# A change to a kernel

A Trainium2 kernel in raw Bass. Each change is traced through the code before it is run; then its result is given, and at the end why.

## The inputs

From the reference program:

~~~python
kernel_name = 'mk_flamingo_gated_d1_seqx_r8_4f330a'
~~~

The reference program's inputs, by name, type and shape:

~~~text
x: float32 [4, 256, 256]
ctx_1024: float32 [4, 64, 128]
mask_BxS2_bf1: bool [4, 64]
g_xattn: float32 [1]
g_ffn: float32 [1]
L0_xattn_Wq: float32 [256, 2048]
L0_xattn_Wk: float32 [128, 1024]
L0_xattn_Wv: float32 [128, 1024]
L0_xattn_Wo: float32 [2048, 256]
L0_ffn_gate_w: float32 [4, 256]
L0_ffn_w1: float32 [4, 512, 256]
L0_ffn_w3: float32 [4, 512, 256]
L0_ffn_w2: float32 [4, 256, 512]
L0_ffn_sw1: float32 [256, 256]
L0_ffn_sw3: float32 [256, 256]
L0_ffn_sw2: float32 [256, 256]
~~~

## The kernel

This version passes the check below. Parts that the changes do not touch are left out, as marked.

~~~python
import math
from contextlib import ExitStack
import concourse.bass as bass
from concourse import mybir
F32 = mybir.dt.float32
F32R = mybir.dt.float32r
BF16 = mybir.dt.bfloat16
I32 = mybir.dt.int32
U32 = mybir.dt.uint32
U8 = mybir.dt.uint8
ALU = mybir.AluOpType
ACT = mybir.ActivationFunctionType
AX = mybir.AxisListType
P = 128
NB, T, D = 4, 256, 256
S, DV = 64, 128
NH, NG, HD = 16, 8, 128
KD = D // P
NT = NB * T // P
TPB = T // P
NE, H, HS = 4, 512, 256
JE, JS = H // P, HS // P
NM = JS + NE * JE
SW = NH * S
# ... lines 25 to 31 stand in the diff
RS = 4
SCALE = float(HD) ** -0.5
EPS = 1e-5
MASKED = 1e30
HALVES = [(0, 4), (4, 8)]
GROUPS = [(0, 4), (4, 8)]
FIRST = (2 * 4 * P - NE * (P - 1) + P - 1) // P
# ... lines 39 to 41 left out
    eng.wait_ge(sem, n)
def build(nc, x, ctxT_kv0, mask, gates, kvq, wo, gwT, ffn, ident_c, before_c, out):
    with ExitStack() as ctx:
        def sb(name, shape, dt=F32):
# ... lines 46 to 55 stand in the diff
        PT_hi = sb("PT_hi", [P, NG, P], F32R)
        PT_lo = sb("PT_lo", [P, NG, P], F32R)
        w_hi = sb("w_hi", [P, JS, FFC], F32R)
        w_lo = sb("w_lo", [P, JS, FFC], F32R)
        raw = sb("raw", [P, RS, FFC])
        probs = sb("probs", [P, TPB, SW])
        xn0 = sb("xn0", [P, TPB, D])
        xn2 = sb("xn2", [P, 2, D])
        ident = sb("ident", [P, P])
# ... lines 65 to 70 stand in the diff
        gates_sb = sb("gates_sb", [P, 2])
        tg = sb("tg", [P, 2])
        gw_sb = sb("gw_sb", [P, KD * NE])
        gw = sb("gw", [P, KD, 2 * NE], F32R)
# ... lines 75 to 85 left out
        mhalf = sb("mhalf", [P, NT])
        euler = sb("euler", [P, NT * NE])
        mx = sb("mx", [P, TPB, NH])
        den = sb("den", [P, TPB, NH])
        rcp = sb("rcp", [P, TPB, NH])
        logits = sb("logits", [P, NT, NE])
        lmax = sb("lmax", [P, NT])
        lsub = sb("lsub", [P, NT, NE])
        lexp = sb("lexp", [P, NT, NE])
# ... lines 95 to 107 left out
        hit = sb("hit", [P, NT * NE, NJ], BF16)
        val = sb("val", [P, NT * NE, 5], BF16)
        iota_j = sb("iota_j", [P, P])
        iota_i = sb("iota_i", [P, NBLK])
# ... lines 112 to 123 left out
        warm = sb("warm", [P, 1])
        past = sb("past", [P, NBLK, NE])
        pskip = sb("pskip", [P, NBLK, NE])
        csum = sb("csum", [P, NBLK])
        col = sb("col", [P, NBLK], I32)
        exp_of = sb("exp_of", [P, NBLK], I32)
        tok_tab = sb("tok_tab", [P, NCOL], U32)
# ... lines 131 to 156 stand in the diff
        raw_wo = probs[:, 0, :].rearrange("p (s n) -> p s n", s=2)
        VT = probs[:, 1, 0:2 * NB * S].rearrange("p (s n) -> p s n", s=2)
        ctx_kv0 = probs[:, 1, 2 * NB * S:2 * NB * S + NB * S + 2 * HD]
        ctx_sb = ctx_kv0[:, 0:NB * S]
# ... lines 161 to 164 left out
        x2d = nc.dram_tensor("x2d", (NT * P, D), F32, kind="Internal").ap()
# ... lines 166 to 169 left out
        sh_ps, sd_ps = bankQ[:, 0, 0:HS], bankQ[:, 1, 0:D]
        turn_ps = bankS[:, 0, :]
        y_acc = bankS[:, 1, 0:D]
        pv_acc = [{NT - 3: bankP[:, 0, 0:D], NT - 2: bankP[:, 1, 0:D]}.get(n, y_acc) for n in range(NT)]
# ... lines 174 to 176 left out
        tab_ps = bankR[:, 1, 128:128 + NE * 5 * NJ].rearrange("p (e v j) -> p e v j", e=NE, v=5)
# ... lines 178 to 193 left out
        sc_ps, mx_ok, sub_ok, exp_ok = sem("sc_ps"), sem("mx_ok"), sem("sub_ok"), sem("exp_ok")
        den_ok, rcp_ok, p_ok = sem("den_ok"), sem("rcp_ok"), sem("p_ok")
        pt_ps, pt_hi, pt_lo = sem("pt_ps"), sem("pt_hi"), sem("pt_lo")
        pv_ps, x1_ok, st2, mv2_ok = sem("pv_ps"), sem("x1_ok"), sem("st2"), sem("mv2_ok")
# ... lines 198 to 202 left out
        lsub_ok, lexp_ok, keep_ok, place_done = sem("lsub_ok"), sem("lexp_ok"), sem("keep_ok"), sem("place_done")
        lists, route, spot_ok, sel_ok, comb_ok, wpart = sem("lists"), sem("route"), sem("spot_ok"), sem("sel_ok"), sem("comb_ok"), sem("wpart")
# ... lines 205 to 211 left out
        u_ps, h_silu, h_gate, h_ps, h_hi, h_lo, y_ps, y_ok, y_add = [sem(n) for n in (
            "u_ps", "h_silu", "h_gate", "h_ps", "h_hi", "h_lo", "y_ps", "y_ok", "y_add")]
# ... lines 214 to 217 left out
        def by_head(ap):
            return ap.rearrange("p (h s) -> p h s", s=S)
        def xtile(n):
            return x_sb[:, bass.ds(n * D, D)]
# ... lines 222 to 225 left out
        def _(sp):
# ... lines 227 to 233 left out
            def load_ffn(m):
                if m >= RS:
                    sp.wait_ge(wf_lo, m - RS + 1)
                s = (m + 2) % RS
                sp.dma_start(raw[:, s, :], ffn[m]).then_inc(ffn_ld[s], 16)
            def store_x2(n):
                sp.wait_ge(xn2_ok, n + 1)
                sp.dma_start(x2d[cols(n), :], xn2[:, n % 2, :]).then_inc(x2_st[n % 2], 16)
# ... lines 242 to 252 left out
            sp.dma_start(x_sb[:, :].rearrange("p (t d) -> p t d", d=D), x.rearrange("(t p) d -> p t d", p=P)).then_inc(x_ld, 16)
# ... lines 254 to 260 left out
            load_ffn(0)
            load_ffn(1)
            sp.wait_ge(wq_lo, NG)
# ... lines 264 to 274 stand in the diff
                sp.dma_start(out[cols(n), :], xtile(n)).then_inc(base_st, 16)
            sp.wait_ge(base_st, 16 * NT)
            sp.wait_ge(y_add, 16 * NBLK)
        @block.tensor
        def _(pe):
            def keys_values(g, s, n):
                if isinstance(g, int) and g == 0:
                    pe.wait_ge(ctx_ld, 16)
                    w = ctx_kv0[:, NB * S:]
# ... lines 284 to 287 left out
                pe.matmul(bankP[:, s, 0:NB * S], w[:, 0:HD], ctx_sb[:, :], start=True, stop=True)
                pe.matmul(bankP[:, s, NB * S:], w[:, HD:], ctx_sb[:, :], start=True, stop=True).then_inc(kv_ps, 1)
            def query_side(g, s):
                pe.wait_ge(kv_sb, g + 1)
                pe.wait_ge(wq_lo, g + 1)
                for hh in range(2):
                    wait(pe, a_lo, (g - 1) * 2 + hh + 1)
                    for k in range(KD):
                        c = hh * D + k * P
                        mm = split3(pe, bankQ[:, hh, k * D:(k + 1) * D], w_hi[:, s, c:c + P], w_lo[:, s, c:c + P],
                                    KT_hi[:, s, :], KT_lo[:, s, :], True, True)
                    mm.then_inc(a_ps, 1)
            def output_side(g, s, n):
                pe.wait_ge(wo_ld[s], (n + 1) * 16)
                for pair in range(2):
                    wait(pe, vo_lo, (g - 1) * 2 + pair + 1)
                    for r in range(2):
                        b = pair * 2 + r
                        for hh in range(2):
                            mm = pe.matmul(bankR[hh * S:(hh + 1) * S, pair, r * D:(r + 1) * D], VT[:, s, b * S:(b + 1) * S],
                                           raw_wo[:, s, hh * D:(hh + 1) * D], start=True, stop=True)
# ... lines 309 to 317 left out
            def turn_x(b):
                pe.wait_ge(xn_ok, (b + 1) * TPB)
                wait(pe, xt_lo, b)
                for par in range(TPB):
                    for k in range(KD):
                        c = (par * KD + k) * P
                        mm = pe.transpose(turn_ps[:, c:c + P], xn0[:, par, k * P:(k + 1) * P], ident[:, :])
                mm.then_inc(xt_ps, 1)
            def scores_half(n, hf):
                b = n // TPB
                acc = scores_ps[n % 2][:, hf, :]
                pe.matmul(acc, onerow[:, :], bias[:, b * S:(b + 1) * S].unsqueeze(1).to_broadcast([P, NH // 2, S]),
                          start=True, stop=False)
                for k in range(KD):
                    mm = split3(pe, acc, xT_hi[:, k, cols(n)], xT_lo[:, k, cols(n)],
                                A_hi[:, k, b, hf * 512:(hf + 1) * 512], A_lo[:, k, b, hf * 512:(hf + 1) * 512],
                                False, k == KD - 1)
                return mm
            def scores(n):
                pe.wait_ge(xt_lo, n // TPB + 1)
                wait(pe, sub_ok, n - 1)
                scores_half(n, 0)
                scores_half(n, 1).then_inc(sc_ps, 1)
# ... lines 341 to 347 left out
            def attend(n, q):
# ... lines 349 to 353 left out
                for g in range(q * NG // 2, (q + 1) * NG // 2):
                    mm = split3(pe, pv_acc[n], PT_hi[:, g, :], PT_lo[:, g, :], VO_hi[:, n // TPB, g, :], VO_lo[:, n // TPB, g, :],
                                g == 0, g == NG - 1)
                if q == 1:
                    mm.then_inc(pv_ps, 1)
# ... lines 359 to 365 left out
            def turn_x2(n):
                pe.wait_ge(xn2_ok, n + 1)
                wait(pe, lg_rd, n)
                for k in range(KD):
                    mm = pe.transpose(turn_ps[:, k * P:(k + 1) * P], xn2[:, n % 2, k * P:(k + 1) * P], ident[:, :])
                mm.then_inc(x2_ps, 1)
            def gate_logits(n):
                pe.wait_ge(x2_lo, n + 1)
                for k in range(KD):
                    for i, half in enumerate((xT_hi, xT_lo)):
                        mm = pe.matmul(turn_ps[:, 0:2 * NE], half[:, k, cols(n)], gw[:, k, :], start=k + i == 0, stop=k + i == KD)
# ... lines 377 to 450 left out
            def up_block(i, e):
# ... lines 452 to 455 left out
                for mat in range(2):
                    for k in range(KD):
                        o = (mat * KD + k) * P
                        mm = split3(pe, up_ps[i % 2][:, mat, :], gT_hi[:, i % 2, k * P:(k + 1) * P], gT_lo[:, i % 2, k * P:(k + 1) * P],
                                    hi[:, :, o:o + P], lo[:, :, o:o + P], k == 0, k == KD - 1)
                    mm.then_inc(u_ps, 1)
            def turn_hidden(i):
                pe.wait_ge(h_gate, i + 1)
                wait(pe, h_lo, i)
                for j in range(JE):
                    mm = pe.transpose(hid_ps[:, j * P:(j + 1) * P], hid_f[:, i % 2, j * P:(j + 1) * P], ident[:, :])
                mm.then_inc(h_ps, 1)
            def down_block(i, e):
                pe.wait_ge(h_lo, i + 1)
                wait(pe, y_ok, i)
                hi = e_hi[:, bass.ds(e, 1), :].rearrange("p a (j c) -> p (a j) c", c=FFC)
                lo = e_lo[:, bass.ds(e, 1), :].rearrange("p a (j c) -> p (a j) c", c=FFC)
                for j in range(JE):
                    o = slice(j * P, (j + 1) * P)
                    mm = split3(pe, y_acc, hT_hi[:, i % 2, o], hT_lo[:, i % 2, o], hi[:, j, UPC:FFC], lo[:, j, UPC:FFC],
                                j == 0, j == JE - 1)
                mm.then_inc(y_ps, 1)
# ... lines 478 to 495 left out
            scores_half(0, 1).then_inc(sc_ps, 1)
# ... lines 497 to 561 left out
            for i in range(NBLK):
                if i + 1 < NBLK:
                    turn_block(i + 1)
# ... lines 565 to 582 stand in the diff
            def split_wq(g, s, n):
                act.wait_ge(kvq_ld[s], (n + 1) * 16)
                wait(act, a_ps, (g - 1) * 2)
                act.copy(w_hi[:, s, 0:2 * D], raw_kvq[:, s, 2 * HD:KVQ]).then_inc(wq_hi, 1)
            def split_k(g, s):
                act.wait_ge(kv_ps, g + 1)
                act.copy(KT_hi[:, s, :], bankP[:, s, 0:NB * S]).then_inc(k_hi, 1)
            def evict_query_side(g):
                for hh in range(2):
                    act.wait_ge(a_ps, g * 2 + hh + 1)
                    act.copy(A_hi[:, :, :, bass.ds(g * 2 * S + hh * S, S)],
                             bankQ[:, hh, :].rearrange("p (k b s) -> p k b s", k=KD, b=NB)).then_inc(a_hi, 1)
            def evict_output_side(g):
                for pair in range(2):
                    act.wait_ge(vo_ps, g * 2 + pair + 1)
                    act.copy(VO_hi[:, pair * 2:pair * 2 + 2, bass.ds(g, 1), :].rearrange("p b a n -> p b (a n)"),
# ... lines 599 to 609 left out
            def normal_x(b):
                wait(act, xt_ps, b)
                for n in range(b * TPB, (b + 1) * TPB):
                    act.activation(xn0[:, n % TPB, :], xtile(n), ACT.Identity, bias=mrneg[:, n:n + 1],
                                   scale=rstd[:, n:n + 1]).then_inc(xn_ok, 1)
            def split_x(b):
                act.wait_ge(xt_ps, b + 1)
                act.copy(xT_hi[:, :, b * TPB * P:(b + 1) * TPB * P].rearrange("p k (t n) -> p t k n", n=P),
                         turn_ps.rearrange("p (t k n) -> p t k n", t=TPB, k=KD)).then_inc(xt_hi, 1)
            def exponent(n):
                act.wait_ge(sub_ok, n + 1)
                act.activation(probs[:, n % 2, :], probs[:, n % 2, :], ACT.Exp, scale=SCALE).then_inc(exp_ok, 1)
# ... lines 622 to 631 left out
            def split_x2(n):
                act.wait_ge(x2_ps, n + 1)
                act.copy(xT_hi[:, :, cols(n)], turn_ps[:, 0:D].rearrange("p (k n) -> p k n", k=KD)).then_inc(x2_hi, 1)
            def split_w(m):
                s = (m + 2) % RS
                act.wait_ge(ffn_ld[s], (m // RS + 1) * 16)
                if m < JS:
                    act.wait_ge(a_ps, 2 * NG)
# ... lines 640 to 646 stand in the diff
                act.wait_ge(s_up, n + 1)
                wait(act, s_ps, n - 1)
                act.activation(s_hid[:, n % 2, :], su_ps[n % 2][:, 0:HS], ACT.Silu).then_inc(s_silu, 1)
            def shared_split(n):
                act.wait_ge(s_ps, n + 1)
                wait(act, s_dn, n - 1)
                act.copy(sT_hi[:, n % 2, :], sh_ps).then_inc(s_hi, 1)
            def shared_out(n):
                act.wait_ge(s_dn, n + 1)
                wait(act, xf_ok, n - 1)
                act.activation(s_y[:, n % 2, :], sd_ps, ACT.Copy, scale=tg[:, 1:2]).then_inc(s_out, 1)
            def split_block(i):
                act.wait_ge(g_ps, i + 1)
                wait(act, u_ps, 2 * (i - 1))
                act.copy(gT_hi[:, i % 2, :], turn_ps[:, 0:D]).then_inc(g_hi, 1)
            def silu_block(i):
                act.wait_ge(u_ps, 2 * i + 1)
                wait(act, h_ps, i - 1)
                act.activation(hid_f[:, i % 2, :], up_ps[i % 2][:, 0, :], ACT.Silu).then_inc(h_silu, 1)
            def split_hidden(i):
                act.wait_ge(h_ps, i + 1)
                wait(act, y_ps, i - 1)
                act.copy(hT_hi[:, i % 2, :], hid_ps).then_inc(h_hi, 1)
            def column_of(i):
                if i in (0, FIRST):
                    act.wait_ge(list_ok, 1 if i == 0 else 2)
                return act.value_load(col[0:1, i:i + 1], min_val=0, max_val=(NE * NJ if i < FIRST else NCOL) - 1)
            def out_block(i, c):
                act.wait_ge(y_ps, i + 1)
                if i in (0, FIRST):
                    act.wait_ge(wgt_ok, 1 if i == 0 else 2)
                wait(act, y_add, 16 * (i - 3))
                act.activation(y_blk[:, i % 4, :], y_acc, ACT.Copy,
                               scale=(wgt_first if i < FIRST else wgt_tab)[:, bass.ds(c, 1)]).then_inc(y_ok, 1)
# ... lines 681 to 685 left out
            act.copy(gw[:, :, 0:NE], gw_sb[:, :].rearrange("p (k e) -> p k e", k=KD)).then_inc(gwhi_ok, 1)
# ... lines 687 to 698 left out
            split_w(0)
            for hf, ready, done in ((0, sub_half, exp_half), (1, sub_ok, exp_ok)):
                act.wait_ge(ready, 1)
                act.activation(first_tile[:, hf, :], first_tile[:, hf, :], ACT.Exp, scale=SCALE).then_inc(done, 1)
                if hf == 0:
                    split_x(1)
            split_w(1)
# ... lines 706 to 709 left out
            split_p(0, 1)
            split_x(2)
            exponent(2)
# ... lines 713 to 758 stand in the diff
            shared_out(NT - 2)
            shared_out(NT - 1)
            c = [column_of(0)]
            for i in range(NBLK):
# ... lines 763 to 776 stand in the diff
            def split_kv(g, s):
                dve.wait_ge(k_hi, g + 1)
                dve.tensor_tensor(KT_lo[:, s, :], bankP[:, s, 0:NB * S], KT_hi[:, s, :].bitcast(F32), ALU.subtract)
                wait(dve, vo_ps, (g - 1) * 2)
                dve.tensor_copy(VT[:, s, :], bankP[:, s, NB * S:]).then_inc(kv_sb, 1)
            def evict_query_side(g):
                for hh in range(2):
                    dve.wait_ge(a_hi, g * 2 + hh + 1)
                    o = bass.ds(g * 2 * S + hh * S, S)
                    dve.tensor_tensor(A_lo[:, :, :, o], bankQ[:, hh, :].rearrange("p (k b s) -> p k b s", k=KD, b=NB),
                                      A_hi[:, :, :, o].bitcast(F32), ALU.subtract).then_inc(a_lo, 1)
            def evict_output_side(g):
                for pair in range(2):
                    dve.wait_ge(vo_hi, g * 2 + pair + 1)
                    dve.tensor_tensor(VO_lo[:, pair * 2:pair * 2 + 2, bass.ds(g, 1), :].rearrange("p b a n -> p b (a n)"),
                                      bankR[:, pair, :].rearrange("p (b n) -> p b n", b=2),
                                      VO_hi[:, pair * 2:pair * 2 + 2, bass.ds(g, 1), :].rearrange("p b a n -> p b (a n)").bitcast(F32),
# ... lines 794 to 803 left out
            def mask_row():
# ... lines 805 to 808 left out
                dve.tensor_reduce(anyvalid[:, :], mask_f[:, :].rearrange("p (b s) -> p b s", s=S), AX.X, ALU.max).then_inc(prep, 1)
            def split_x(b):
                dve.wait_ge(xt_hi, b + 1)
                for par in range(TPB):
                    o = cols(b * TPB + par)
                    ins = dve.tensor_tensor(xT_lo[:, :, o], turn_ps[:, par * D:(par + 1) * D].rearrange("p (k n) -> p k n", k=KD),
                                            xT_hi[:, :, o].bitcast(F32), ALU.subtract)
                ins.then_inc(xt_lo, 1)
            def by_head_ps(n):
                return scores_ps[n % 2][:, :, :].rearrange("p a (h s) -> p (a h) s", s=S)
            def maximum(n):
                dve.wait_ge(sc_ps, n + 1)
                dve.tensor_reduce(mx[:, n % 2, :], by_head_ps(n), AX.X, ALU.max).then_inc(mx_ok, 1)
            def less_max(n):
                dve.wait_ge(mx_ok, n + 1)
                wait(dve, pt_ps, 2 * (n - 1))
                dve.tensor_tensor(by_head(probs[:, n % 2, :]), by_head_ps(n), mx[:, n % 2, :].unsqueeze(2).to_broadcast([P, NH, S]),
# ... lines 826 to 847 left out
            def add_attention(n):
                dve.wait_ge(pv_ps, n + 1)
                b = n // TPB
# ... lines 851 to 857 left out
            def split_x2(n):
                dve.wait_ge(x2_hi, n + 1)
                dve.tensor_tensor(xT_lo[:, :, cols(n)], turn_ps[:, 0:D].rearrange("p (k n) -> p k n", k=KD),
                                  xT_hi[:, :, cols(n)].bitcast(F32), ALU.subtract).then_inc(x2_lo, 1)
# ... lines 862 to 864 left out
            def shared_gate(n):
                dve.wait_ge(s_silu, n + 1)
                dve.tensor_tensor(s_hid[:, n % 2, :], su_ps[n % 2][:, HS:2 * HS], s_hid[:, n % 2, :], ALU.mult).then_inc(s_gate, 1)
            def shared_split(n):
                dve.wait_ge(s_hi, n + 1)
                dve.tensor_tensor(sT_lo[:, n % 2, :], sh_ps, sT_hi[:, n % 2, :].bitcast(F32), ALU.subtract).then_inc(s_lo, 1)
            def choose(h):
                t0, t1 = GROUPS[h]
                k, nt = h * 10, t1 - t0
                lg = logits[:, t0:t1, :]
                def pairs(ap):
                    return ap[:, t0:t1, :].rearrange("p t (e j) -> p t e j", e=NE)
                dve.wait_ge(lg_rd, t1)
                dve.wait_ge(made_ok, 2)
                dve.tensor_reduce(lmax[:, t0:t1], lg, AX.X, ALU.max).then_inc(route, 1)
                dve.tensor_tensor(pairs(gt), lg.unsqueeze(2).to_broadcast([P, nt, NE, NE]),
                                  lg.unsqueeze(3).to_broadcast([P, nt, NE, NE]), ALU.is_gt).then_inc(route, 1)
                dve.tensor_tensor(pairs(eq), lg.unsqueeze(2).to_broadcast([P, nt, NE, NE]),
                                  lg.unsqueeze(3).to_broadcast([P, nt, NE, NE]), ALU.is_equal).then_inc(route, 1)
                dve.wait_ge(route, k + 1)
                dve.tensor_tensor(lsub[:, t0:t1, :], lg, lmax[:, t0:t1].unsqueeze(2).to_broadcast([P, nt, NE]),
                                  ALU.subtract).then_inc(lsub_ok, 1)
                dve.wait_ge(route, k + 3)
                dve.tensor_tensor(eq[:, t0:t1, :], eq[:, t0:t1, :], before[:, :].unsqueeze(1).to_broadcast([P, nt, NE * NE]),
                                  ALU.mult).then_inc(route, 1)
                dve.wait_ge(route, k + 4)
                dve.tensor_tensor(gt[:, t0:t1, :], gt[:, t0:t1, :], eq[:, t0:t1, :], ALU.add).then_inc(route, 1)
                dve.wait_ge(route, k + 5)
                dve.tensor_reduce(rank[:, t0:t1, :], pairs(gt), AX.X, ALU.add).then_inc(route, 1)
                dve.wait_ge(route, k + 6)
# ... lines 895 to 901 stand in the diff
                t0, t1 = GROUPS[h]
# ... lines 903 to 909 stand in the diff
                dve.wait_ge(route, k + 1)
                dve.tensor_scalar(slot[:, a:z], place[:, a:z], P - 1, None, ALU.bitwise_and).then_inc(route, 1)
                dve.tensor_scalar(blk[:, a:z], place[:, a:z], 7, None, ALU.logical_shift_right).then_inc(route, 1)
            def spots(h, t0, t1):
                a, z = t0 * NE, t1 * NE
                dve.wait_ge(route, h * 10 + 9)
                dve.tensor_tensor(spot[:, a:z, :], iota_j[:, :].unsqueeze(1).to_broadcast([P, z - a, P]),
                                  slot[:, a:z].unsqueeze(2).to_broadcast([P, z - a, P]), ALU.is_equal).then_inc(spot_ok, 1)
            def select(h):
                a, z = GROUPS[h][0] * NE, GROUPS[h][1] * NE
                n = z - a
                dve.tensor_tensor(hit[:, a:z, :], iota_j[:, 0:NJ].unsqueeze(1).to_broadcast([P, n, NJ]),
                                  blk[:, a:z].unsqueeze(2).to_broadcast([P, n, NJ]), ALU.is_equal).then_inc(route, 1)
                dve.wait_ge(route, h * 10 + 10)
                dve.wait_ge(spot_ok, 2 * h + 2)
                dve.tensor_tensor(sel[:, a:z, :, :], hit[:, a:z, :].unsqueeze(2).to_broadcast([P, n, 2, NJ]),
                                  val[:, a:z, 0:2].unsqueeze(3).to_broadcast([P, n, 2, NJ]), ALU.mult).then_inc(sel_ok, 1)
# ... lines 927 to 933 stand in the diff
                dve.reciprocal(lrcp[:, t0:t1], lsum[:, t0:t1]).then_inc(wpart, 1)
                dve.wait_ge(wpart, k + 2)
                dve.tensor_tensor(lexp[:, t0:t1, :], lexp[:, t0:t1, :], lrcp[:, t0:t1].unsqueeze(2).to_broadcast([P, t1 - t0, NE]),
                                  ALU.mult).then_inc(wpart, 1)
                dve.wait_ge(wpart, k + 3)
                dve.tensor_tensor(comb[:, a:z].rearrange("p (t e) -> p t e", e=NE), lexp[:, t0:t1, :], keep[:, t0:t1, :],
                                  ALU.mult).then_inc(wpart, 1)
                dve.wait_ge(wpart, k + 4)
                dve.tensor_copy(val[:, a:z, 2], comb[:, a:z]).then_inc(wpart, 1)
                dve.wait_ge(wpart, k + 5)
                dve.tensor_tensor(cres[:, a:z], comb[:, a:z], val[:, a:z, 2], ALU.subtract).then_inc(comb_ok, 1)
                dve.wait_ge(comb_ok, h * 3 + 1)
                dve.tensor_copy(val[:, a:z, 3], cres[:, a:z]).then_inc(comb_ok, 1)
                dve.wait_ge(comb_ok, h * 3 + 2)
                dve.tensor_tensor(val[:, a:z, 4], cres[:, a:z], val[:, a:z, 3], ALU.subtract).then_inc(comb_ok, 1)
                dve.wait_ge(comb_ok, h * 3 + 3)
                dve.tensor_tensor(selw[:, a:z, :, :], hit[:, a:z, :].unsqueeze(2).to_broadcast([P, n, 3, NJ]),
                                  val[:, a:z, 2:5].unsqueeze(3).to_broadcast([P, n, 3, NJ]), ALU.mult).then_inc(selw_ok, 1)
            def list_first():
# ... lines 953 to 957 left out
                dve.tensor_scalar(full_end[:, 1:], blk_end[:, 1:], float(FIRST), None, ALU.min).then_inc(lists, 1)
                dve.wait_ge(lists, 3)
                dve.tensor_tensor(taken[:, 0:NE], full_end[:, 1:], full_end[:, 0:NE], ALU.subtract).then_inc(lists, 1)
                dve.tensor_tensor(past[:, 0:FIRST, :], iota_i[:, 0:FIRST].unsqueeze(2).to_broadcast([P, FIRST, NE]),
                                  full_end[:, 1:].unsqueeze(1).to_broadcast([P, FIRST, NE]), ALU.is_ge).then_inc(lists, 1)
                dve.wait_ge(lists, 4)
                dve.tensor_scalar(skip[:, :], taken[:, 0:NE], -1.0, float(NJ), ALU.mult, ALU.add).then_inc(lists, 1)
                dve.tensor_tensor(ahead[:, :], taken[:, 1:], taken[:, 0:NE], ALU.subtract).then_inc(lists, 1)
                list_end(0, FIRST, 0.0, 7)
            def list_rest():
                dve.wait_ge(settled, 2)
                dve.tensor_scalar(nblk[:, :], count_i[:, :], 7, None, ALU.logical_shift_right).then_inc(lists, 1)
                dve.wait_ge(lists, 11)
                dve.tensor_tensor(left[:, :], nblk[:, :], taken[:, 0:NE], ALU.subtract).then_inc(lists, 1)
                dve.wait_ge(lists, 12)
                dve.tensor_tensor_scan(blk_end[:, 1:], ones4[:, :], left[:, :], 0.0, ALU.mult, ALU.add).then_inc(lists, 1)
                dve.scalar_tensor_tensor(skip[:, :], ahead[:, :], float(NJ), left[:, :], ALU.add, ALU.subtract).then_inc(lists, 1)
                dve.wait_ge(lists, 13)
                n = NBLK - FIRST
                dve.tensor_tensor(past[:, FIRST:, :], iota_i[:, 0:n].unsqueeze(2).to_broadcast([P, n, NE]),
                                  blk_end[:, 1:].unsqueeze(1).to_broadcast([P, n, NE]), ALU.is_ge).then_inc(lists, 1)
                list_end(FIRST, NBLK, taken[:, 0:1], 15)
# ... lines 980 to 990 left out
            def read_tokens(h):
                dve.wait_ge(tok_ps, h + 1)
                with nc.allow_low_precision("small whole numbers"):
                    dve.tensor_reduce(tok_tab[:, 0:NE * NJ].rearrange("p (e j) -> p e j", e=NE),
                                      tab_ps[:, :, 0:2, :].rearrange("p e v j -> p e j v"), AX.X, ALU.add).then_inc(tokt_ok, 1)
                dve.wait_ge(tokt_ok, h + 1)
            def read_weights(h):
                dve.wait_ge(wgt_ps, h + 1)
                dve.tensor_reduce((wgt_first, wgt_tab)[h][:, 0:NE * NJ].rearrange("p (e j) -> p e j", e=NE),
                                  tab_ps[:, :, 2:5, :].rearrange("p e v j -> p e j v"), AX.X, ALU.add).then_inc(wgt_ok, 1)
            def tokens_of(i):
                c = dve.value_load(col[0:1, i:i + 1], min_val=0, max_val=NCOL - 1)
                dve.tensor_copy(tok[:, i:i + 1], tok_tab[:, bass.ds(c, 1)]).then_inc(tok_ok, 1)
            def split_block(i):
                dve.wait_ge(g_hi, i + 1)
                dve.tensor_tensor(gT_lo[:, i % 2, :], turn_ps[:, 0:D], gT_hi[:, i % 2, :].bitcast(F32), ALU.subtract).then_inc(g_lo, 1)
            def gate_block(i):
                dve.wait_ge(h_silu, i + 1)
                dve.wait_ge(u_ps, 2 * i + 2)
                dve.tensor_tensor(hid_f[:, i % 2, :], up_ps[i % 2][:, 1, :], hid_f[:, i % 2, :], ALU.mult).then_inc(h_gate, 1)
            def split_hidden(i):
                dve.wait_ge(h_hi, i + 1)
                dve.tensor_tensor(hT_lo[:, i % 2, :], hid_ps, hT_hi[:, i % 2, :].bitcast(F32), ALU.subtract).then_inc(h_lo, 1)
# ... lines 1014 to 1019 left out
            dve.memset(wgt_tab[:, NE * NJ:], 0.0)
            dve.memset(mhalf[:, :], -0.5)
# ... lines 1022 to 1041 left out
            for hf, ready, mx_done, sub_done in ((0, sc_half, mx_half, sub_half), (1, sc_ps, mx_ok, sub_ok)):
# ... lines 1043 to 1046 left out
                dve.tensor_tensor(by_head(first_tile[:, hf, :]), by_head_ps(0)[:, h, :],
                                  mx[:, 0, h].unsqueeze(2).to_broadcast([P, NH // 2, S]), ALU.subtract).then_inc(sub_done, 1)
# ... lines 1049 to 1059 left out
            dve.tensor_tensor(gw[:, :, NE:], gw_sb[:, :].rearrange("p (k e) -> p k e", k=KD), gw[:, :, 0:NE].bitcast(F32), ALU.subtract).then_inc(gwlo_ok, 1)
# ... lines 1061 to 1082 left out
            for n in range(2, 6):
# ... lines 1084 to 1086 left out
                split_x2(n - 2)
# ... lines 1088 to 1096 left out
            split_x2(4)
# ... lines 1098 to 1102 left out
            choose(0)
            split_p(7, 1)
            split_x2(5)
            add_attention(6)
            statistics(6)
# ... lines 1108 to 1128 stand in the diff
            read_tokens(0)
            tokens_of(0)
            tokens_of(1)
            shared_gate(4)
            shared_split(3)
            tokens_of(2)
            tokens_of(3)
# ... lines 1136 to 1172 stand in the diff
            def split_wq(g, s):
                pool.wait_ge(wq_hi, g + 1)
                pool.tensor_tensor(w_lo[:, s, 0:2 * D], raw_kvq[:, s, 2 * HD:KVQ], w_hi[:, s, 0:2 * D].bitcast(F32),
                                   ALU.subtract).then_inc(wq_lo, 1)
            def finish_x(h):
                t0, t1 = HALVES[h]
                pool.wait_ge(vare_ok, h + 1)
                pool.tensor_tensor(rstd[:, t0:t1], vare[:, t0:t1], mhalf[:, t0:t1], ALU.pow).then_inc(rstd_ok, 1)
                pool.wait_ge(rstd_ok, h + 1)
                pool.tensor_tensor(mrneg[:, t0:t1], mneg[:, t0:t1], rstd[:, t0:t1], ALU.mult).then_inc(mrneg_ok, 1)
            def normal_p(n):
                pool.wait_ge(rcp_ok, n + 1)
                pool.tensor_tensor(by_head(probs[:, n % 2, :]), by_head(probs[:, n % 2, :]),
                                   rcp[:, n % 2, :].unsqueeze(2).to_broadcast([P, NH, S]), ALU.mult).then_inc(p_ok, 1)
            def scale_x2(n):
# ... lines 1188 to 1190 left out
                pool.tensor_tensor(rstd2[:, n:n + 1], vare2[:, n:n + 1], mhalf[:, n:n + 1], ALU.pow).then_inc(rstd2_ok, 1)
                pool.wait_ge(rstd2_ok, n + 1)
                pool.tensor_scalar(mrneg2[:, n:n + 1], mv2[:, n * 2:n * 2 + 1], -1.0, rstd2[:, n:n + 1], ALU.mult, ALU.mult).then_inc(mrneg2_ok, 1)
            def split_w(m):
                pool.wait_ge(wf_hi, m + 1)
                if m < JS:
# ... lines 1197 to 1203 stand in the diff
                t0, t1 = GROUPS[h]
                pool.wait_ge(lsub_ok, h + 1)
                pool.tensor_tensor(lexp[:, t0:t1, :], euler[:, t0 * NE:t1 * NE].rearrange("p (t e) -> p t e", e=NE),
                                   lsub[:, t0:t1, :], ALU.pow).then_inc(lexp_ok, 1)
            def add_shared(n):
                pool.wait_ge(s_out, n + 1)
                pool.tensor_tensor(xtile(n), xtile(n), s_y[:, n % 2, :], ALU.add).then_inc(xf_ok, 1)
            def gather(i):
                if i == 0:
                    for s in range(2):
                        pool.wait_ge(x2_st[s], 64)
                pool.wait_ge(tok_ok, i + 1)
                wait(pool, g_ps, i - 3)
                pool.indirect_dma_start(out=x_blk[:, i % 4, :], out_offset=None, in_=x2d[:, :],
                                        in_offset=bass.IndirectOffsetOnAxis(ap=tok[:, i:i + 1], axis=0),
                                        bounds_check=NT * P - 1).then_inc(gx_ld[i % 4], 16)
# ... lines 1220 to 1229 left out
            pool.iota(iota_i[:, :], [[1, NBLK]], base=0, channel_multiplier=0, allow_small_or_imprecise_dtypes=True)
# ... lines 1231 to 1233 left out
            pool.iota(tok_tab[:, NE * NJ:], [[0, NE - 1]], base=0, channel_multiplier=1)
# ... lines 1235 to 1243 left out
                for s in range(2):
                    split_wq(it * 2 + s, s)
            finish_x(1)
            split_w(0)
# ... lines 1248 to 1287 stand in the diff
    import concourse.bacc as bacc
    from concourse import mybir as _mybir
    from concourse.bass_utils import run_bass_kernel_spmd
    a = np.asarray
    kv = [a(w).reshape(DV, NG, HD).transpose(1, 0, 2) for w in (L0_xattn_Wk, L0_xattn_Wv)]
    ctxT = a(ctx_1024).transpose(2, 0, 1).reshape(DV, NB * S)
    wqT = a(L0_xattn_Wq).reshape(D, NG, 2, HD).transpose(1, 3, 2, 0).reshape(NG, HD, 2 * D)
    wo = a(L0_xattn_Wo).reshape(NG, 2, HD, D).transpose(0, 2, 1, 3).reshape(NG, HD, 2 * D)
    def hidden_tiles(w1, w3, w2):
        n = w1.shape[0] // P
        ups = [w.reshape(n, P, KD, P).transpose(0, 3, 2, 1).reshape(n, P, KD * P) for w in (w1, w3)]
        return np.concatenate(ups + [w2.T.reshape(n, P, D)], axis=2)
# ... lines 1300 to 1302 left out
    arrays = {
        "x": a(x).reshape(NB * T, D),
        "ctxT_kv0": np.concatenate([ctxT, kv[0][0], kv[1][0]], axis=1),
        "mask": np.broadcast_to(a(mask_BxS2_bf1).view(np.uint8).reshape(1, NB * S), (P, NB * S)),
# ... lines 1307 to 1309 left out
        "gwT": a(L0_ffn_gate_w).reshape(NE, KD, P).transpose(2, 1, 0).reshape(P, KD * NE),
# ... lines 1311 to 1316 left out
    for name, v in arrays.items():
        v = np.ascontiguousarray(v)
        feed[f"{name}_dram"] = v
        args.append(nc.dram_tensor(f"{name}_dram", v.shape, _mybir.dt.from_np(v.dtype), kind="ExternalInput").ap())
    out = nc.dram_tensor("out_dram", (NB * T, D), F32, kind="ExternalOutput").ap()
    build(nc, *args, out)
    r = run_bass_kernel_spmd(nc, [feed], core_ids=[0])
    return r.results[0]["out_dram"].reshape(NB, T, D)
~~~

## The check

Each version is built for the chip and then run in the instruction-level simulator with its race detector on. The run must end, and the outputs must be finite and agree with the reference within bounds. A version can fail by a data race, a semaphore race, a deadlock, NaN or inf, wrong values, a read of memory that it has not written, or a refusal by the build. The simulator fills memory that was never written with NaN and refuses most reads of bytes that still belong to an earlier tile. The race detector takes semaphore waits and drains, with what follows from them, as order. Queue order serves between TensorE's matmuls and transposes, except in the row-tile case below; on another engine it does not order a compute instruction's write after an earlier compute instruction's read, whatever the distance. It also counts as data races, when nothing orders them, two engines on one PSUM bank and 32-partition quadrant, reads included; two matmuls from different row tiles of one tiling mode into one bank and quadrant; and two Pool instructions in which different Q7 cores both read or both write the same 16 partitions, the cores being counted from each operand's start partition. A wait on an engine's compute instruction covers its earlier compute instructions. Most reads of SBUF or PSUM bytes last written under another tensor's name are refused, padding included.

## Change 1, to the kernel above

~~~diff
--- before.py
+++ after.py
@@ -25,7 +25,7 @@
 KVQ = 2 * HD + 2 * D
 UPC = 2 * KD * P
 FFC = UPC + D
-REG = 4 * SW * KD
+REG = 2 * SW * KD
 NBLK = 2 * NT + NE - 1
 NJ = NT
 NCOL = NE * NJ + NE - 1
@@ -46,10 +46,10 @@
             return ctx.enter_context(nc.sbuf_tensor(name, shape, dt))
         def sem(name):
             return ctx.enter_context(nc.semaphore(name))
-        reg = sb("reg", [P, NB, REG], F32R)
-        reg_at = nc.sbuf_base - NB * REG * 4
-        def over(name, b, at, shape, dt):
-            return nc.alloc_sbuf_tensor_at(name, shape, dt, offset=reg_at + (b * REG + at) * 4)
+        reg = sb("reg", [P, 2 * NB * REG], F32R)
+        reg_at = nc.sbuf_base - 2 * NB * REG * 4
+        def over(name, at, shape, dt):
+            return nc.alloc_sbuf_tensor_at(name, shape, dt, offset=reg_at + at * 4)
         x_sb = sb("x_sb", [P, NT * D])
         xT_hi = sb("xT_hi", [P, KD, NT * P], F32R)
         xT_lo = sb("xT_lo", [P, KD, NT * P], F32R)
@@ -65,6 +65,7 @@
         before = sb("before", [P, NE * NE])
         mask_u8 = sb("mask_u8", [P, NB * S], U8)
         bias = sb("bias", [P, NB * S], F32R)
+        bias_at = nc.sbuf_base - NB * S * 4
         onerow = sb("onerow", [P, P], F32R)
         anyvalid = sb("anyvalid", [P, NB])
         tga = sb("tga", [P, NB])
@@ -131,26 +132,28 @@
         wgt_tab = sb("wgt_tab", [P, NCOL])
         wgt_first = sb("wgt_first", [P, NE * NJ])
         tok = sb("tok", [P, NBLK], U32)
-        A_hi = reg[:, :, 0:2 * SW].rearrange("p b (k n) -> p k b n", k=KD)
-        A_lo = reg[:, :, 2 * SW:4 * SW].rearrange("p b (k n) -> p k b n", k=KD)
-        VO_hi = reg[:, :, 4 * SW:6 * SW].rearrange("p b (g n) -> p b g n", g=NG)
-        VO_lo = reg[:, :, 6 * SW:8 * SW].rearrange("p b (g n) -> p b g n", g=NG)
+        A_all = reg[:, 0:NB * REG].rearrange("p (b n) -> p b n", b=NB)
+        VO_all = reg[:, NB * REG:].rearrange("p (b n) -> p b n", b=NB)
+        A_hi = A_all[:, :, 0:2 * SW].rearrange("p b (k n) -> p k b n", k=KD)
+        A_lo = A_all[:, :, 2 * SW:].rearrange("p b (k n) -> p k b n", k=KD)
+        VO_hi = VO_all[:, :, 0:2 * SW].rearrange("p b (g n) -> p b g n", g=NG)
+        VO_lo = VO_all[:, :, 2 * SW:].rearrange("p b (g n) -> p b g n", g=NG)
         WE = JE * FFC
-        e_hi = reg[:, :, 0:WE]
-        e_lo = reg[:, :, WE:2 * WE]
-        SP = 2 * WE
-        spot = over("spot", 0, SP, [P, NT * NE, P], BF16)
-        s_hid = over("s_hid", 1, SP, [P, 2, HS], F32)
-        s_y = over("s_y", 1, SP + 512, [P, 2, D], F32)
-        sT_hi = over("sT_hi", 1, SP + 1024, [P, 2, HS], F32R)
-        sT_lo = over("sT_lo", 1, SP + 1536, [P, 2, HS], F32R)
-        hT = over("hT", 2, SP, [P, 2, 2, H], F32R)
+        e_all = reg[:, 0:NE * 2 * WE].rearrange("p (e n) -> p e n", e=NE)
+        e_hi, e_lo = e_all[:, :, 0:WE], e_all[:, :, WE:]
+        SP2, SP3 = (NB + 2) * REG, (NB + 3) * REG
+        spot = over("spot", SP2, [P, NT * NE, P], BF16)
+        s_hid = over("s_hid", SP2 + 2048, [P, 2, HS], F32)
+        s_y = over("s_y", SP2 + 2560, [P, 2, D], F32)
+        sT_hi = over("sT_hi", SP2 + 3072, [P, 2, HS], F32R)
+        sT_lo = over("sT_lo", SP2 + 3584, [P, 2, HS], F32R)
+        hT = over("hT", SP3, [P, 2, 2, H], F32R)
         hT_hi, hT_lo = hT[:, :, 0, :], hT[:, :, 1, :]
-        sel = over("sel", 2, SP + 1024, [P, NT * NE, 2, NJ], BF16)
+        sel = nc.alloc_sbuf_tensor_at("sel", [P, NT * NE, 2, NJ], BF16, offset=bias_at)
         selw = sb("selw", [P, NT * NE, 3, NJ], BF16)
-        gT_hi = over("gT_hi", 3, SP, [P, 2, KD * P], F32R)
-        gT_lo = over("gT_lo", 3, SP + 512, [P, 2, KD * P], F32R)
-        hid_f = over("hid_f", 3, SP + 1024, [P, 2, H], F32)
+        gT_hi = over("gT_hi", SP3 + 2048, [P, 2, KD * P], F32R)
+        gT_lo = over("gT_lo", SP3 + 2560, [P, 2, KD * P], F32R)
+        hid_f = over("hid_f", SP3 + 3072, [P, 2, H], F32)
         x_blk = probs[:, 0, :].rearrange("p (s n) -> p s n", s=4)
         y_blk = probs[:, 1, :].rearrange("p (s n) -> p s n", s=4)
         raw_kvq = raw
@@ -264,11 +267,14 @@
             sp.wait_ge(kv_ps, NG)
             for m in range(2, 6):
                 load_ffn(m)
+            load_ffn(6)
+            load_ffn(7)
             store_x2(0)
-            for n in range(1, 7):
-                load_ffn(2 * n + 4)
+            for n in range(1, 6):
+                load_ffn(2 * n + 6)
                 store_x2(n)
-                load_ffn(2 * n + 5)
+                load_ffn(2 * n + 7)
+            store_x2(6)
             store_x2(7)
             for n in range(NT):
                 sp.wait_ge(xf_ok, n + 1)
@@ -565,18 +571,21 @@
                 up_block(i, e[i])
                 if i + 1 < NBLK:
                     e.append(expert_of(i + 1))
-                if i > 0:
+                if 0 < i < NBLK - 1:
                     turn_hidden(i - 1)
-                if i > 1:
+                if 1 < i < NBLK - 1:
                     down_block(i - 2, e[i - 2])
-                if i == 0:
+                if i == 1:
                     weight_table(0)
-                if i == 1:
+                if i == 2:
                     token_table(1)
-                if i == 4:
+                if i == 5:
                     weight_table(1)
+                if i == NBLK - 2:
+                    down_block(NBLK - 3, e[NBLK - 3])
+                    turn_hidden(NBLK - 2)
+            down_block(NBLK - 2, e[NBLK - 2])
             turn_hidden(NBLK - 1)
-            down_block(NBLK - 2, e[NBLK - 2])
             down_block(NBLK - 1, e[NBLK - 1])
         @block.scalar
         def _(act):
@@ -640,7 +649,9 @@
                     to = w_hi[:, m, :]
                 else:
                     e, j = divmod(m - JS, JE)
-                    act.wait_ge(sc_ps, (e + 1) * TPB)
+                    act.wait_ge(*((sc_ps, 2 * TPB + e * TPB) if e < NE - 1 else (pv_ps, 2 * TPB)))
+                    if e == NE - 2:
+                        act.wait_ge(pv_ps, TPB)
                     to = e_hi[:, e, j * FFC:(j + 1) * FFC]
                 act.copy(to, raw[:, s, :]).then_inc(wf_hi, 1)
             def shared_silu(n):
@@ -713,46 +724,49 @@
             normal_x(3)
             split_w(2)
             split_p(1, 0)
+            split_w(3)
             split_p(1, 1)
             split_x(3)
             exponent(3)
-            split_w(3)
+            split_w(4)
             normal_x2(0)
+            split_w(5)
             split_p(2, 0)
             for n in range(2, 6):
                 split_p(n, 1)
                 split_x2(n - 2)
                 exponent(n + 2)
-                split_w(2 * n)
+                split_w(2 * n + 2)
                 normal_x2(n - 1)
-                split_w(2 * n + 1)
+                split_w(2 * n + 3)
                 split_p(n + 1, 0)
             split_p(6, 1)
             split_x2(4)
-            act.activation(warm[:, :], mhalf[:, 0:1], ACT.Silu)
-            split_w(12)
+            split_w(14)
             normal_x2(5)
+            split_w(15)
             split_p(7, 0)
             split_p(7, 1)
             split_x2(5)
-            split_w(13)
+            split_w(16)
             normal_x2(6)
+            act.wait_ge(lsub_ok, 1)
+            t1 = GROUPS[0][1]
+            act.activation(lexp[:, 0:t1, :], lsub[:, 0:t1, :], ACT.Exp).then_inc(lexp_ok, 1)
+            act.activation(warm[:, :], mhalf[:, 0:1], ACT.Silu)
             split_x2(6)
             shared_silu(0)
             normal_x2(7)
             shared_silu(1)
-            split_w(14)
+            split_w(17)
             shared_split(0)
             split_x2(7)
             shared_silu(2)
             shared_split(1)
-            split_w(15)
             for n in range(3, NT):
                 shared_silu(n)
                 shared_out(n - 3)
                 shared_split(n - 1)
-                if n < 5:
-                    split_w(13 + n)
             shared_out(NT - 3)
             split_block(0)
             shared_split(NT - 1)
@@ -763,14 +777,17 @@
                 if i + 1 < NBLK:
                     split_block(i + 1)
                 silu_block(i)
-                if i > 0:
+                if 0 < i < NBLK - 1:
                     split_hidden(i - 1)
-                if i > 1:
+                if 1 < i < NBLK - 1:
                     out_block(i - 2, c[i - 2])
                 if i + 1 < NBLK:
                     c.append(column_of(i + 1))
+                if i == NBLK - 2:
+                    out_block(NBLK - 3, c[NBLK - 3])
+                    split_hidden(NBLK - 2)
+            out_block(NBLK - 2, c[NBLK - 2])
             split_hidden(NBLK - 1)
-            out_block(NBLK - 2, c[NBLK - 2])
             out_block(NBLK - 1, c[NBLK - 1])
         @block.vector
         def _(dve):
@@ -895,7 +912,7 @@
                 dve.tensor_scalar(keep16[:, t0:t1, :], rank[:, t0:t1, :], 2.0, None, ALU.is_lt).then_inc(keep_ok, 1)
                 dve.tensor_scalar(rest[:, t0:t1, :], rank[:, t0:t1, :], 2.0, None, ALU.is_ge).then_inc(wpart, 1)
                 dve.tensor_scalar(keep[:, t0:t1, :], rank[:, t0:t1, :], 2.0, tg[:, 1:2], ALU.is_lt, ALU.mult).then_inc(wpart, 1)
-                dve.wait_ge(wpart, h * 8 + 1)
+                dve.wait_ge(wpart, h * 3 + 1)
                 dve.tensor_tensor(rest[:, t0:t1, :], rest[:, t0:t1, :], from_end[:, t0:t1].unsqueeze(2).to_broadcast([P, nt, NE]),
                                   ALU.mult).then_inc(wpart, 1)
             def settle(h):
@@ -903,7 +920,7 @@
                 a, z = t0 * NE, t1 * NE
                 k = h * 10 + 6
                 dve.wait_ge(place_done, h + 1)
-                dve.wait_ge(wpart, h * 8 + 3)
+                dve.wait_ge(wpart, h * 3 + 3)
                 dve.tensor_tensor(place[:, a:z].rearrange("p (t e) -> p t e", e=NE), place_ps[h][:, t0:t1, :], rest[:, t0:t1, :],
                                   ALU.add).then_inc(route, 1)
                 dve.tensor_scalar(count_i[:, :], count_ps[h], float(h * (P - 1)), None, ALU.add).then_inc(settled, 1)
@@ -927,7 +944,7 @@
             def weigh(h):
                 t0, t1 = GROUPS[h]
                 a, z = t0 * NE, t1 * NE
-                n, k = z - a, h * 8 + 3
+                n, k = z - a, 6 + h * 5
                 dve.wait_ge(lexp_ok, h + 1)
                 dve.tensor_reduce(lsum[:, t0:t1], lexp[:, t0:t1, :], AX.X, ALU.add).then_inc(wpart, 1)
                 dve.wait_ge(wpart, k + 1)
@@ -1108,21 +1125,21 @@
             aggregate(6)
             read_logits(5)
             settle(0)
+            spots(0, 0, 2)
+            split_x2(6)
             add_attention(7)
             statistics(7)
             aggregate(7)
-            split_x2(6)
             shared_gate(0)
             read_logits(6)
-            spots(0, 0, 2)
+            spots(0, 2, 4)
             shared_gate(1)
             shared_split(0)
             split_x2(7)
-            spots(0, 2, 4)
+            select(0)
             shared_gate(2)
             shared_split(1)
             read_logits(7)
-            select(0)
             list_first()
             shared_gate(3)
             shared_split(2)
@@ -1136,37 +1153,40 @@
             shared_gate(5)
             shared_split(4)
             tokens_of(4)
-            weigh(0)
+            choose(1)
             shared_gate(6)
             shared_split(5)
-            choose(1)
+            settle(1)
             shared_gate(7)
             shared_split(6)
+            spots(1, 4, 6)
             split_block(0)
             shared_split(7)
-            settle(1)
             for i in range(NBLK):
                 if i + 1 < NBLK:
                     split_block(i + 1)
                 gate_block(i)
                 if i == 0:
-                    spots(1, 4, 6)
+                    weigh(0)
                     spots(1, 6, 8)
+                if 0 < i < NBLK - 1:
+                    split_hidden(i - 1)
+                if i == NBLK - 2:
+                    split_hidden(NBLK - 2)
+                if i == 1:
                     select(1)
+                    list_rest()
+                if i == 2:
                     read_weights(0)
-                if i > 0:
-                    split_hidden(i - 1)
-                if i == 1:
-                    list_rest()
                     read_tokens(1)
                     tokens_of(FIRST)
                     tokens_of(FIRST + 1)
-                if i == 2:
+                if i == 3:
                     weigh(1)
-                if i == 4:
+                if i == 5:
                     read_weights(1)
-                if i > 1 and i + FIRST < NBLK:
-                    tokens_of(i + FIRST)
+                if i > 2 and i + FIRST - 1 < NBLK:
+                    tokens_of(i + FIRST - 1)
             split_hidden(NBLK - 1)
         @block.gpsimd
         def _(pool):
@@ -1197,7 +1217,6 @@
                     lo, hi = w_lo[:, m, :], w_hi[:, m, :]
                 else:
                     e, j = divmod(m - JS, JE)
-                    pool.wait_ge(pv_ps, (e + 1) * TPB)
                     lo, hi = (w[:, e, j * FFC:(j + 1) * FFC] for w in (e_lo, e_hi))
                 pool.tensor_tensor(lo, raw[:, (m + 2) % RS, :], hi.bitcast(F32), ALU.subtract).then_inc(wf_lo, 1)
             def raise_e(h):
@@ -1248,40 +1267,40 @@
             normal_p(0)
             split_w(1)
             normal_p(1)
+            split_w(2)
             normal_p(2)
+            split_w(3)
             scale_x2(0)
+            split_w(4)
             normal_p(3)
+            split_w(5)
             for n in range(2, 6):
-                split_w(2 * n - 2)
+                split_w(2 * n + 2)
                 scale_x2(n - 1)
-                split_w(2 * n - 1)
+                split_w(2 * n + 3)
                 normal_p(n + 2)
-            split_w(10)
+            split_w(14)
             scale_x2(5)
-            split_w(11)
+            split_w(15)
             scale_x2(6)
-            split_w(12)
+            split_w(16)
             scale_x2(7)
-            raise_e(0)
-            split_w(13)
-            split_w(14)
-            split_w(15)
+            split_w(17)
             add_shared(0)
             add_shared(1)
-            gather(0)
-            gather(1)
-            split_w(16)
-            gather(2)
-            gather(3)
-            split_w(17)
-            for n in range(2, NT):
+            add_shared(2)
+            for i in range(4):
+                gather(i)
+            for n in range(3, NT):
                 add_shared(n)
             gather(4)
             raise_e(1)
             for i in range(NBLK):
                 scatter(i)
-                if i + FIRST < NBLK:
-                    gather(i + FIRST)
+                if i == 0:
+                    gather(FIRST)
+                if i + FIRST + 1 < NBLK:
+                    gather(i + FIRST + 1)
 def kernel(x, ctx_1024, mask_BxS2_bf1, g_xattn, g_ffn, L0_xattn_Wq, L0_xattn_Wk, L0_xattn_Wv, L0_xattn_Wo,
            L0_ffn_gate_w, L0_ffn_w1, L0_ffn_w3, L0_ffn_w2, L0_ffn_sw1, L0_ffn_sw3, L0_ffn_sw2):
     import numpy as np
~~~

### Trace

1. Hunks in order.
- REG 8192→4096.
- `reg` becomes flat and `over` loses `b`; `bias_at` is new.
- A, VO, e, spot, s_*, hT, gT and hid_f move; `sel` lies on `bias`.
- SP: `load_ffn(6)`, `(7)` come before `store_x2(0)`.
- PE: tables one trip later, new tail.
- ACT `split_w`: new sc_ps/pv_ps waits. The ACT schedule runs weights two ahead, does Exp for lexp half 0, and has a new tail.
- DVE: wpart bases `h*3`, `6+h*5`; `choose(1)`, `settle(1)` earlier, `weigh(0)` later.
- Pool: pv_ps wait gone, `raise_e(0)` gone, `add_shared`/`gather` reordered.

2. Layout in floats. `2*NB*REG` = 32768, the old size. A_all is 0..16384, 4096 per batch; VO_all is 16384..32768. WE = 4*768 = 3072, so expert e takes 6144e..6144e+6144, ending at 24576 = SP2. SP2 holds spot (4096 bf16 = 2048), s_hid, s_y, sT_hi and sT_lo (512 each), ending at 28672 = SP3. SP3 holds hT 2048, gT 512+512, hid_f 1024, ending at 32768. No overlap among the new tenants.

3. Do the experts overwrite live A or VO? Expert 0 covers A batches 0 and 1; the wait is sc_ps>=4, tiles 0..3. Expert 1 reaches 12288, A batches 1 and 2; sc_ps>=6. Expert 2 covers A batch 3 and half of VO batch 0; sc_ps>=8 and `act.wait_ge(pv_ps, TPB)`. Expert 3 is 18432..24576, VO batches 0 and 1; pv_ps>=4. Each count matches the last reader. Pool's e_lo write waits wf_hi m+1, which follows ACT's wait, so the removed Pool wait is covered.

4. Is VO batch 2 free (pv_ps>=6) for spot and the s_ buffers? `spots(0, 0, 2)` follows `add_attention(6)` on DVE, which waits pv_ps>=7. `shared_silu(0)` follows `split_x2(6)`, waiting x2_ps>=7; PE's `turn_x2(6)` needs xn2 of tile 6, made from attention tile 6. Covered. VO batch 3: gT is first written after g_ps 1, which follows gather(0), and that waits both x2_st at 64, all eight tiles stored. Covered; hid_f and hT come later.

5. `sel` on `bias`: 32*2*8 bf16 = 1024 bytes, and bias is 256*4 = 1024. The last bias reader is scores(7). `select(0)` comes after tile 7's attention, which rests on sc_ps 8. sel is read under its own name, with sel_ok as signal. Closed, except that the reader's body is left out.

6. Does lexp_ok race, now with two incrementers? ACT increments after lsub_ok 1; Pool's `raise_e(1)` increments after lsub_ok 2. If Pool could come first, `weigh(0)`'s wait for 1 would be ambiguous. Pool first runs `add_shared(0)` onward, waiting s_out, which ACT raises after its Exp; a wait on an ACT instruction covers earlier ones. Ordered. exp(lsub) equals euler^lsub. The scalar engine page of the Trainium skill gives Exp a small table error, far below anything that alters finite results here; routing uses logits, not lexp. ACT's lsub wait cannot lock: DVE runs `choose(0)` before `add_attention(6)`, and `normal_x2(6)` already needs the latter.

7. wpart: choose(0) makes 1..3, choose(1) 4..6 (waits 4; settle(1) waits 6). weigh(0) with k=6 makes 7..11 and waits 7..11. weigh(1) with k=11 makes 12..16. Consistent. route: choose(0) 6, settle(0) 9, select(0) 10, choose(1) 16, settle(1) 19, select(1) 20. spot_ok is 4 before select(1): spots(1,4,6) before the loop, spots(1,6,8) in i=0. Good.

8. SP, ACT and Pool rings. load(7) waits wf_lo 4, Pool `split_w(3)`, needing ACT `split_w(3)` after `split_p(1,0)`; neither needs store_x2(0). Middle: load(11) follows store_x2(2), whose normal_x2(2) is in ACT trip n=3, while split_w(11) is in n=4. Last: load(17) waits wf_lo 14 and follows store_x2(5); normal_x2(5) precedes split_w(17). All 18 tiles load once: 0..7, then 8..17.

9. ACT `split_w(2)` now wants sc_ps>=4 straight after exponent(2), before split_p(1,0). Can scores(3) be stuck behind it? scores(3) itself waits xt_lo 2 and sub_ok 2, both met. Likewise split_w(6) wants sc_ps 6 after exponent(4), and split_w(10) wants 8 after exponent(6). This works if PE issues scores one tile ahead of its transposes; PE lines 497-561 are left out. Open. The same lines decide whether the placement for `settle(1)` comes before work needing `shared_split(6)`; open too.

10. Block loop. DVE i=2 `read_weights(0)` needs PE's `weight_table(0)` in PE i=1, fed by weigh(0) in DVE i=0. PE's `token_table(1)` in i=2 needs sel_ok 2 from DVE i=1. Before it come turn_hidden(1), down_block(0), needing h_lo 1 from DVE i=1. out_block(0) in ACT i=2 waits wgt_ok 1, given in DVE i=2 after only split_block(3), gate_block(2), split_hidden(1), whose inputs PE issues before token_table(1). FIRST = 643//128 = 5; column_of(5) at ACT i=4 needs list_ok 2 from DVE i=1. read_tokens(1) overwrites tok_tab after tokens_of(4); DVE's own route waits in choose(1) lie between and cover that read.

11. Tokens: 5 and 6 at i=2, then i+4 from i=3 to 14, ending at 18. Gathers: 0..4, 5 and 6 after scatter(0), then i+6 up to 18. gather(i+6) waits g_ps i+3, PE trip i+1, before down_block(i) in trip i+2; its token is in DVE trip i+2. No cycle. Step 10's bank question: tab_ps shares bankR[1], and the table bodies are left out. The new order places settle(1) before weigh(0), so a weight table fed by weigh(0) follows settle(1) on DVE.

12. Tail, NBLK=19. PE i=17: turn_hidden(16), down(15), down(16), turn_hidden(17); after the loop down(17), turn_hidden(18), down(18). ACT: split_hidden(16), out(15), out(16), split_hidden(17); then out(17), split_hidden(18), out(18). DVE: split_hidden(16), (17) in i=17, (18) at the end. down(16) waits y_ok 16 from out(15); turn_hidden(17) waits h_lo 17; split_hidden(17) waits y_ps 16. Each block appears once and all waits are met.

13. Weighing: every printed wait matches the moved memory and counters. The riskiest new access is expert 2's write over VO batch 0, closed by `act.wait_ge(pv_ps, TPB)` with sc_ps>=8. What remains is a possible deadlock from unseen PE order around scores(3) and the second placement; nothing printed shows it. The forecast is a pass.

Verdict before the run: it passes the check (chance of passing: 73 in 100).

### Result

The version passed the check. It also gave the right result on a Trainium2 chip.

## Why change 1 passed

A near version failed with a data race:

~~~text
RaceCondition: Single-core race (core 0)
WRITE(hT_54) without proper synchronization with prior op WRITE(sel_55) which is DVE instruction #266, but this WRITE is only synchronized with DVE instructions through #264.
Prior Instruction I-5508 : DVE TensorTensor wait:S[spot_ok]>=4 out=[dt.bfloat16@sel_55_set+256:[[512, 128], [1, 256]]] in=[dt.bfloat16@hit_set+128:[[256, 128], [8, 16], [0, 2], [1, 8]], dt.bfloat16@val_set+80:[[160, 128], [5, 16], [1, 2], [0, 8]]] op=AluOpType.mult  update:S[sel_ok]++1
Current Instruction I-4393 : ACT TensorCopy wait:S[h_ps]>=2 out=[dt.float32r@hT_54_set+1024:[[2048, 128], [1, 512]]] in=[dt.float32@bankR_set:[[1024, 128], [1, 512]]]  update:S[h_hi]++1
~~~

From that version to this one:

~~~diff
--- before.py
+++ after.py
@@ -66,4 +66,5 @@
         mask_u8 = sb("mask_u8", [P, NB * S], U8)
         bias = sb("bias", [P, NB * S], F32R)
+        bias_at = nc.sbuf_base - NB * S * 4
         onerow = sb("onerow", [P, P], F32R)
         anyvalid = sb("anyvalid", [P, NB])
@@ -149,5 +150,5 @@
         hT = over("hT", SP3, [P, 2, 2, H], F32R)
         hT_hi, hT_lo = hT[:, :, 0, :], hT[:, :, 1, :]
-        sel = over("sel", SP3 + 1024, [P, NT * NE, 2, NJ], BF16)
+        sel = nc.alloc_sbuf_tensor_at("sel", [P, NT * NE, 2, NJ], BF16, offset=bias_at)
         selw = sb("selw", [P, NT * NE, 3, NJ], BF16)
         gT_hi = over("gT_hi", SP3 + 2048, [P, 2, KD * P], F32R)
~~~

The easiest place to break was `sel`. Before the change it lay at `SP + 1024`, inside `hT`. There `select(1)` ran in DVE trip 0, ahead of `gate_block(1)`, whose `h_gate` 2 releases `turn_hidden(1)` and then ACT's `split_hidden(1)`. `token_table(1)` stood in PE trip 1, ahead of `turn_hidden(1)` in trip 2. The change moves `select(1)` after `gate_block(1)` and `token_table(1)` after `turn_hidden(1)`, so both protections go.

In the near version `sel` still lies at `SP3 + 1024` and takes floats 1024 to 1279 there. ACT's write `hT_54_set+1024` with `h_ps` >= 2 is `split_hidden(1)` on floats 1024 to 1535. The message pairs it with the DVE write `sel_55_set+256`, `spot_ok` >= 4, which is `select(1)`. ACT is ordered only through DVE #264, and the `sel` write is #266.

Here `offset=bias_at` puts the 1024-byte `sel` exactly on the 1024-byte `bias`. The last printed reader of `bias` is `scores(7)`. DVE reaches `select(0)` after `add_attention(7)`, whose `pv_ps` >= 8 follows those scores. The rule, that off TensorE one name's bytes may be reused only when a wait or an explicit drain, or what follows from them, orders the engines' accesses, comes from the check and the message.

The trace in hindsight. The forecast was right. Step 5 decided it: equal sizes of 1024 bytes and the last `bias` read before `select(0)`; it did not say what leaving `sel` inside `hT` would have done.

Step 9 is false in "straight after exponent(2)": `normal_x(3)` stands between it and `split_w(2)`. Step 11 is false in "Step 10's bank question": step 10 raised none.

The layout, the `wpart`, `route` and `spot_ok` counts, the load ring and the tail recount as written. Steps 5, 9 and 11 rested partly on left-out bodies: the table readers and the PE order. The pass settles for the checker that scores(3) is not stuck and that the placement for `settle(1)` and the `bankR` use are ordered; the chip run gave the right result too.

To carry over. When a reordering moves the writer or reader of a buffer that overlays another tensor, recheck the waits between the two names' accesses. If the buffer moves to a new host, compare byte sizes and find the host's last reader.
